# A change to a kernel

A Trainium2 kernel in raw Bass for eight cores. Each change is traced through the code before it is run; then its result is given, and at the end why.

## The inputs

From the reference program:

~~~python
kernel_name = 'mk_conv_preact_d2_conv_nchw96_61ad1a'
~~~

The reference program's inputs, by name, type and shape, before any split over the cores:

~~~text
x: float32 [2, 96, 96, 96]
L0_conv_W_in: float32 [96, 384]
L0_conv_b_in: float32 [384]
L0_conv_w_dw: float32 [192, 1, 3, 3]
L0_conv_b_dw: float32 [192]
L0_conv_A_log: float32 [768, 16]
L0_conv_Dp: float32 [768]
L0_conv_W_x: float32 [768, 38]
L0_conv_W_delta: float32 [6, 768]
L0_conv_b_delta: float32 [768]
L0_conv_ln_g: float32 [192]
L0_conv_ln_b: float32 [192]
L0_conv_W_out: float32 [192, 96]
L1_conv_xw: float32 [256, 96]
L1_conv_xb: float32 [256]
L1_conv_bcw: float32 [512, 96]
L1_conv_bcb: float32 [512]
L1_conv_dw: float32 [256, 96]
L1_conv_db: float32 [256]
L1_conv_yw: float32 [256, 256]
L1_conv_yb: float32 [256]
L1_conv_mw: float32 [256, 1024]
L1_conv_mb: float32 [256]
L1_conv_gw: float32 [256, 1024]
L1_conv_gb: float32 [256]
L1_conv_ow: float32 [96, 256]
L1_conv_ob: float32 [96]
~~~

## The kernel

This version passes the check below. Parts that the changes do not touch are left out, as marked.

~~~python
from contextlib import ExitStack
import concourse.bass as bass
from concourse import mybir
F32, F32R = mybir.dt.float32, mybir.dt.float32r
ALU = mybir.AluOpType
ACT = mybir.ActivationFunctionType
C, H, W = 96, 96, 96
L = H * W
D = 192
N = 16
EPS = 1e-5
BATCHES, CORES = 2, 8
QUARTERS = CORES // BATCHES
R4 = 4 * W
NR = L // R4
HH = H // 2
PW = W + 2
XR = 5
XB = (HH + 2) // XR
Z_EARLY = 3
SET_AT = {NR // 2 - 5: 0, NR // 2 - 2: 1}
T = 512
TB = T // 128
NCH = L // T
KT = 4 * D // 128
PAIRS = KT // 2
HALF = KT // 2
UC = 384
DTR, B0, C0, XC = 6, 32, 64, 80
LEAD = 7
DELTA_AT = {-1: 0, 2: 1, 4: 2, 6: 3, 8: 4, 10: 5}
def later(table, steps):
    return {at + steps: what for at, what in table.items()}
XDBL_AT, TURN_C_AT = {-4: 0}, {-3: 0}
ABS_EXP_AT, LOG_AT, FINISH_AT, DU_AT = (later(DELTA_AT, steps) for steps in (0, 1, 2, 3))
Y_OUT_AT = 1
STEPS = range(-N - LEAD - 1, (NCH + 1) * N)
ADD, TURN, STATS, RSTD, SHIFT, NORM, BACK, SCALE, GATE, OUT, RESIDUAL = 0, 0, 1, 1, 2, 2, 2, 3, 3, 4, 4
LATE = 0
LAST_LAG = RESIDUAL
IN_RING, N_RING, G_RING, LATE_RING = 4, 2, 3, 4
D_STEPS = (5, 7)
SC_RING = 8
H_RING, DBU_RING = 3, 3
LAT = 256
NPASS = LAT // 128
NDIR = 4
DIRS = (0, 2, 1, 3)
SW = 2 * R4
NS = L // SW
HRING, CRING = 6, 2
LQ = L // QUARTERS
PIECES = 6
TM = LQ // PIECES
YRING = 3
K_ID, K_REV, K_GM, K_MEAN, K_EPS, K_ONE = 0, 128, 256, 256 + C, 384 + C, 385 + C
K_END = K_ONE + 1
ARENA = 48000
IMAGE_PIECES = 6
FOLD_STEP = N - 1
ENGINES = 5
def vmamba_then_s6(nc, x, win, wdw, wdv, v192, wxp, alog, dp, wdel, wout, w1, b1, yw, yb, wt, bm, ow, ob, const, inner,
                   pick, out):
    ctx = ExitStack()
    with ctx:
        def sb(name, shape):
            return ctx.enter_context(nc.sbuf_tensor(name, shape, F32))
        def sem(name):
            return ctx.enter_context(nc.semaphore(name))
        u_d = nc.dram_tensor("u_d", [D, L], F32).ap()
        bc_d = nc.dram_tensor("bc_d", [2, N, T], F32).ap()
        z_d = nc.dram_tensor("z_d", [D, L], F32).ap()
        yf_d = nc.dram_tensor("yf_d", [D, L], F32).ap()
        yb_d = nc.dram_tensor("yb_d", [D, L], F32).ap()
        h_d = [nc.dram_tensor(f"h{ct}_d", [NDIR, 128, L], F32).ap() for ct in range(NPASS)]
        x1_d = nc.dram_tensor("x1_d", [2, C, L], F32).ap()
        mf_d = nc.dram_tensor("mf_d", [128, 8 * 2 * LAT], F32).ap()
        cst = sb("cst", [128, K_END])
        ident = cst[:, K_ID:K_ID + 128]
# ... lines 80 to 84 left out
        picked = ctx.enter_context(nc.sbuf_tensor("picked", [128, 2 * NDIR * PIECES], mybir.dt.uint32))
# ... lines 86 to 102 left out
        b1s = sb("b1s", [128, 8])
# ... lines 104 to 119 left out
        arena_at = nc.sbuf_base - 4 * ARENA
        def lay(at, sizes):
            out_ = []
            for n in sizes:
                out_.append(arena[:, at:at + n])
                at += n
            assert at <= ARENA, at
            return out_
        def part_at(name, at, shape):
            return nc.alloc_sbuf_tensor_at(name, shape, F32R, offset=arena_at + 4 * at).ap()
# ... lines 130 to 145 left out
        taps_hi, taps_lo = (part_at(f"taps_{i}", at_taps + i * 9 * 128, [C + 1, 9, 128]) for i in range(2))
        assert at_taps + 2 * 9 * 128 <= ARENA
        (dt, du, dbu, h, bb, ab, uu, ee, ww, ll, xd, ys, sc, f_wt, f_out) = lay(0, [
            2 * KT * T, 2 * KT * T, DBU_RING * KT * T, H_RING * KT * T, 4 * T, 2 * T, 2 * 4 * T,
            2 * T, 2 * T, 2 * T, T, PAIRS * T, SC_RING * UC, 2 * 2 * LAT, 2 * LAT])
        dt, du = (v.rearrange("p (q k t) -> p q k t", q=2, k=KT) for v in (dt, du))
        dbu = dbu.rearrange("p (q k t) -> p q k t", q=DBU_RING, k=KT)
        h = h.rearrange("p (q k t) -> p q k t", q=H_RING, k=KT)
        bb = bb.rearrange("p (q i t) -> p q i t", q=2, i=2)
        sc = sc.rearrange("p (q c) -> p q c", q=SC_RING)
        ab, ee, ww, ll = (v.rearrange("p (q t) -> p q t", q=2) for v in (ab, ee, ww, ll))
        uu = uu.rearrange("p (q j t) -> p q j t", q=2, j=4)
        ys = ys.rearrange("p (k t) -> p k t", k=PAIRS)
        f_wt = f_wt.rearrange("p (k m) -> p k m", k=2)
        (o_n, o_g, o_z) = lay(L, [N_RING * TB * D, G_RING * 2 * T, LATE_RING * 2 * T])
        (o_in,) = lay(27648, [IN_RING * 4 * T])
        o_in = o_in.rearrange("p (q i j t) -> p q i j t", q=IN_RING, i=2, j=2)
        o_n = o_n.rearrange("p (q b c) -> p q b c", q=N_RING, b=TB)
        o_g, o_z = (v.rearrange("p (q j t) -> p q j t", q=q, j=2) for v, q in ((o_g, G_RING), (o_z, LATE_RING)))
        second, l_0 = lay(0, [2 * L, 2 * L])
        l_av = [v.rearrange("p (i l) -> p i l", i=2) for v in (l_0, second)]
        l_a, l_v = (l_av[0][:, 0, :], l_av[1][:, 1, :]), (l_av[0][:, 1, :], l_av[1][:, 0, :])
        l_w, l_sg, l_t, l_h, l_cp, l_x = lay(4 * L, [8 * 128, 2 * R4, 2 * R4, HRING * SW, CRING * 2 * SW, 2 * R4])
        l_sg, l_t, l_x = (v.rearrange("p (q t) -> p q t", q=2) for v in (l_sg, l_t, l_x))
        l_h = l_h.rearrange("p (q t) -> p q t", q=HRING)
        l_cp = l_cp.rearrange("p (q i t) -> p q i t", q=CRING, i=2)
        l_w, l_x = l_w[0:C, :], l_x[0:C]
        PIECE, WEIGHTS = NDIR * TM, 8 * 2 * LAT
        at_first, at_tail = 2 * L, 4 * L + 8 * 128
        m_w, _, _, *early = lay(at_first, [WEIGHTS] * 3 + [PIECE] * 4)
        m_w = m_w.rearrange("p (k m) -> p k m", k=8)
        w_hi, w_lo = (part_at(f"w_{i}", at_first + (1 + i) * WEIGHTS, [128, 8, 2 * LAT]) for i in range(2))
        late = lay(0, [PIECE] * (PIECES + 2 * YRING - 4))
        *x_early, y_early = (v.rearrange("p (k t) -> p k t", k=NDIR) for v in early)
        late = [v.rearrange("p (k t) -> p k t", k=NDIR) for v in late]
        x_late, y0_late, y1_late = late[:PIECES - 3], late[PIECES - 3:PIECES - 3 + YRING - 1], late[-YRING:]
        m_x = [v[0:C] for v in (*x_early, *x_late)]
        m_y = [y_early, *y0_late], y1_late
        m_g, m_p = (v.rearrange("p (j t) -> p j t", j=2) for v in lay(at_tail, [2 * TM, 2 * TM]))
        at_y_hi, at_y_lo = at_tail + 4 * TM, len(late) * PIECE
        y_hi, y_lo = ([part_at(f"y_{i}_{q}", at + q * 2 * PIECE, [128, 2 * NDIR, TM]) for q in range(2)]
                      for i, at in enumerate((at_y_hi, at_y_lo)))
        assert at_y_hi + 4 * PIECE <= ARENA and at_y_lo + 4 * PIECE <= at_first
        c_weights = l_w[:, 3 * LAT:4 * LAT]
        x_hi, x_lo = (part_at(f"x_{i}", at_first + i * PIECE, [C, NDIR, TM]) for i in range(2))
        c_hi, c_lo = (part_at(f"c_{i}", at_first + 2 * PIECE + i * LAT, [C, LAT]) for i in range(2))
        assert 2 * PIECE + 2 * LAT <= WEIGHTS
        bank = [ctx.enter_context(nc.psum_tensor(f"bank{i}", [128, T], F32)) for i in range(8)]
        P, DA, Y, MIX = bank[0:2], bank[2:4], bank[4:7], bank[7]
        WB = bank[6:8]
        ZP = (bank[4:6], bank[6:8])
        TAP_GROUPS, TAP_BANKS = ((0, 4), (4, 8), (8, 9)), (bank[0], bank[1], bank[5])
# ... lines 198 to 268 left out
        post_sum = sem("post_sum")
        post_turned = sem("post_turned")
        post_stats = sem("post_stats")
        post_var = sem("post_var")
        post_ln = sem("post_ln")
        post_rstd = sem("post_rstd")
        post_shift = sem("post_shift")
        post_norm = sem("post_norm")
        post_back = sem("post_back")
        post_scaled = sem("post_scaled")
        post_gated = sem("post_gated")
        post_out = sem("post_out")
        x1_ready = sem("x1_ready")
        l1_weights_in = sem("l1_weights_in")
        l1_weights_scaled = sem("l1_weights_scaled")
        l1_bias_psum = sem("l1_bias_psum")
        l1_bias = sem("l1_bias")
        l1_zero = sem("l1_zero")
        l1_psum = sem("l1_psum")
        l1_gate = sem("l1_gate")
        l1_bgate = sem("l1_bgate")
        l1_v = sem("l1_v")
        l1_scanned = sem("l1_scanned")
        l1_columns_copied = sem("l1_columns_copied")
        l1_stored = [sem(f"l1_stored_{q}") for q in range(HRING)]
        x1_stored = sem("x1_stored")
        x1_columns_copied = sem("x1_columns_copied")
        x1_columns_stored = [sem(f"x1_columns_stored_{q}") for q in range(2)]
        merge_weights_in = sem("merge_weights_in")
        weight_high = sem("weight_high")
        weight_split = sem("weight_split")
        c_weight_high = sem("c_weight_high")
        c_weight_split = sem("c_weight_split")
        x1_high = sem("x1_high")
        x1_split = sem("x1_split")
        merge_in = [[sem(f"merge_in_{ct}_{p}") for p in range(PIECES)] for ct in range(NPASS)]
        merge_x1_in = [sem(f"merge_x1_in_{p}") for p in range(PIECES)]
        merge_c_psum = sem("merge_c_psum")
        merge_y = sem("merge_y")
        y_high = sem("y_high")
        y_split = sem("y_split")
        merge_psum = sem("merge_psum")
        merge_gate = sem("merge_gate")
# ... lines 312 to 315 left out
        def barrier(eng, index):
            eng.drain().then_inc(phase_done, 1)
            eng.wait_ge(phase_done, ENGINES * (index + 1))
        def wait(eng, semaphore, count):
            if count > 0:
                eng.wait_ge(semaphore, count)
        def is_state(g):
            return 0 <= g < NCH * N
        def piece(step, table):
            for m in (step // N + 1, (step + LEAD) // N + 1):
                if 0 <= m < NCH and step - (m - 1) * N in table:
                    return m, table[step - (m - 1) * N]
            return None
        def delta_bank(m, i):
            return DA[1] if m == 0 and i % 2 else MIX
        def u_of(m, pair):
            u = uu[:, m % 2]
            return (u[:, 0, :], u[:, 2, ::-1], u[:, 1, :])[pair].unsqueeze(1).broadcast_to([128, 2, T])
        def z_with(r):
            rest = NCH - Z_EARLY
            return range(Z_EARLY + rest * r // (NR // 2), Z_EARLY + rest * (r + 1) // (NR // 2))
        def conv_rows(r):
            return p_xp[:, 4 * r:4 * r + 6, :]
        def backward(v, s):
            return v[:, ::-1][:, s * SW:(s + 1) * SW]
        def columns(v, i, width, back=False):
            at = bass.ds(W - width - i * width if back else i * width, width)
            if len(v.shape) == 3:
                return v.rearrange("p i (h w) -> p i w h", w=W)[:, :, at, :]
            return v.rearrange("p (h w) -> p w h", w=W)[:, at, :]
# ... lines 346 to 357 left out
        def folded(c):
            return divmod(c - 1, NPASS + 1) if 1 <= c <= NDIR * (NPASS + 1) else None
        def in_slot(c):
            return IN_RING - 1 - c % IN_RING
        def turns(stages):
            for turn in range(NCH + LAST_LAG):
                for lag, stage in stages:
                    if 0 <= turn - lag < NCH:
                        stage(turn - lag)
        LOADS = 18
        block = ctx.enter_context(nc.Block())
        @block.sync
        def _(sp):
# ... lines 371 to 388 left out
            def store_z(c):
                at = bass.ds(c * T, T)
                sp.wait_ge(z_silu, 2 * (c + 1))
                sp.dma_start(z_d[0:128, at], p_z[:, c % 2, 0, :]).then_inc(z_stored[c % 2], 16)
                sp.dma_start(z_d[128:D, at], p_z[0:64, c % 2, 1, :]).then_inc(z_stored[c % 2], 16)
# ... lines 394 to 408 left out
            for r2 in range(NR // 4):
                for q in range(2):
# ... lines 411 to 413 left out
                    sp.wait_ge(silu_done, r + 1)
                    sp.dma_start(u_d[0:128, bass.ds(r * R4, R4)], p_us[:, q, :]).then_inc(u_stored[q], 16)
                    if r in SET_AT:
                        store_set(SET_AT[r])
            sp.wait_ge(sets_stored, 64)
            for q in range(2):
                sp.wait_ge(u_stored[q], 16 * NR // 4)
            for q in range(2):
                sp.wait_ge(z_stored[q], 32 * NCH // 2)
            barrier(sp, 0)
            def load_u(m):
                wait(sp, du_ready, KT * (m - 1))
                wait(sp, xdbl_psum, m - 1)
                wait(sp, d_added, 2 * (m - 1))
                u, fwd, bwd = uu[:, m % 2], bass.ds(m * T, T), bass.ds(L - T - m * T, T)
                for to, of in ((u[:, 0, :], u_d[0:128, fwd]), (u[0:64, 1, :], u_d[128:D, fwd]),
                               (u[:, 2, :], u_d[0:128, bwd]), (u[64:128, 3, :], u_d[128:D, bwd])):
                    sp.dma_start(to, of).then_inc(u_in[m % 2], 16)
            def store_b(m):
                sp.wait_ge(xdbl_copied, m + 1)
                sp.dma_start(bc_d[m % 2], xd[B0:B0 + N, :]).then_inc(B_stored, 16)
            def store_y(c):
                at = bass.ds(c * T, T)
                sp.wait_ge(y_copied, PAIRS * (c + 1))
                sp.dma_start(yf_d[0:128, at], ys[:, 0, :]).then_inc(y_stored, 16)
                sp.dma_start(yb_d[0:128, at], ys[:, 1, :]).then_inc(y_stored, 16)
                sp.dma_start(yf_d[128:D, at], ys[0:64, 2, :]).then_inc(y_stored, 16)
                sp.dma_start(yb_d[128:D, at], ys[64:128, 2, :]).then_inc(y_stored, 16)
            def spread_b(c, p):
                pair = c * (N // 2) + p
                sp.wait_ge(B_stored, 16 * (c + 1))
                wait(sp, dBu_ready, 4 * (pair - 1))
                sp.dma_start(bb[:, pair % 2, :, :], bc_d[c % 2, p * 2:p * 2 + 2, :].unsqueeze(0).broadcast_to([128, 2, T])) \
                    .then_inc(B_spread[pair % 2], 16)
            def load_merge_part(d):
                part = wt[d * LAT:(d + 1) * LAT, :].rearrange("(k p) m -> p k m", p=128)
                wait(sp, merge_bias_copied, d)
                sp.dma_start(f_wt, part).then_inc(merge_part_in, 16)
            def store_merge_part(d, ct):
                sp.wait_ge(merge_weight_copied, NPASS * d + ct + 1)
                sp.dma_start(mf_d[:, (2 * d + ct) * 2 * LAT:(2 * d + ct + 1) * 2 * LAT], f_out).then_inc(merge_weight_stored, 16)
# ... lines 455 to 471 left out
            def load_sums(c):
                at, q = bass.ds(post[c] * T, T), in_slot(c)
                wait(sp, post_turned, 2 * (c - IN_RING + 1))
                if post[c] in (0, NCH - 1):
                    sp.wait_ge(y_stored, 64 * NCH)
                back = bass.ds(L - T - post[c] * T, T)
                for i, (of, where) in enumerate(((yf_d, at), (yb_d, back))):
                    sp.dma_start(o_in[:, q, i, 0, :], of[0:128, where]).then_inc(post_in[q], 16)
                    sp.dma_start(o_in[0:64, q, i, 1, :], of[128:D, where]).then_inc(post_in[q], 16)
# ... lines 481 to 487 left out
            def load_later_sums(c):
                if c:
                    load_sums(c)
            def load_late(c):
                at, late = bass.ds(post[c] * T, T), c % LATE_RING
                wait(sp, post_gated, 2 * (c - LATE_RING + 1))
                sp.dma_start(o_z[:, late, 0, :], z_d[0:128, at]).then_inc(post_z_in[late], 16)
                sp.dma_start(o_z[0:64, late, 1, :], z_d[128:D, at]).then_inc(post_z_in[late], 16)
                sp.dma_start(xr[:, at], x[0, :, at]).then_inc(post_z_in[late], 16)
            turns([(ADD, load_later_sums), (LATE, load_late)])
            sp.dma_start(l_w, w1).then_inc(l1_weights_in, 16)
            barrier(sp, 2)
            sp.dma_start(x1_d[0], xr).then_inc(x1_stored, 16)
            for n, (ct, d, s) in enumerate(scans):
                for r in range(2 * n, 2 * n + 2) if n < NS else ():
                    sp.wait_ge(x1_columns_copied, r + 1)
                    sp.dma_start(x1_d[1, :, r * R4:(r + 1) * R4], l_x[:, r % 2, :]).then_inc(x1_columns_stored[r % 2], 16)
                sp.wait_ge(l1_scanned, n + 1)
                if n + 1 == first_half:
                    sp.wait_ge(merge_weight_stored, 16 * NPASS * NDIR)
                    sp.dma_start(m_w.rearrange("p k m -> p (k m)"), mf_d).then_inc(merge_weights_in, 16)
                sp.dma_start(h_d[ct][DIRS[d], :, s * SW:(s + 1) * SW], l_h[:, n % HRING, :]).then_inc(l1_stored[n % HRING], 16)
            for q in range(HRING):
                sp.wait_ge(l1_stored[q], len(scans) // HRING * 16)
            barrier(sp, 3)
            for m in range(PIECES):
# ... lines 514 to 518 left out
        def _(pool):
# ... lines 520 to 529 left out
            def times_u(m, pair):
                ks = slice(2 * pair, 2 * pair + 2)
                pool.wait_ge(dt_ready, KT * m + 2 * pair + 2)
                wait(pool, dBu_ready, 2 * N * (m - 1))
                pool.tensor_tensor(du[:, m % 2, ks, :], dt[:, m % 2, ks, :], u_of(m, pair), ALU.mult).then_inc(du_ready, 2)
            def keep_carry(g):
                n, slot = g % N, (g - 1) % H_RING
                last = h[:, slot:slot + 2, :, T - 1] if slot + 1 < H_RING else h[:, ::-2, :, T - 1]
                pool.wait_ge(scanned, KT * (g + 1))
                pool.tensor_copy(carry[:, n - 1:n + 1, :], last).then_inc(carry_kept, 2)
            def state(g):
                c, n = divmod(g, N)
                pair = g // 2
                if n % 2 == 0:
                    pool.wait_ge(B_spread[pair % 2], 16 * (pair // 2 + 1))
                b = bb[:, pair % 2, n % 2, :].unsqueeze(1).broadcast_to([128, HALF, T])
                for half in range(2):
                    ks = slice(half * HALF, (half + 1) * HALF)
                    pool.wait_ge(du_ready, KT * c + (half + 1) * HALF)
                    wait(pool, scanned, KT * (g - DBU_RING) + (half + 1) * HALF)
                    pool.tensor_tensor(dbu[:, g % DBU_RING, ks, :], du[:, c % 2, ks, :], b, ALU.mult).then_inc(dBu_ready, 1)
            for step in STEPS:
                if is_state(step - 1) and step % 2 == 0:
                    keep_carry(step - 1)
                if is_state(step + 1):
                    state(step + 1)
                if (made := piece(step, DU_AT)) and made[1] % 2:
                    times_u(made[0], made[1] // 2)
            barrier(pool, 1)
            def gate(c):
                pool.wait_ge(post_z_in[c % LATE_RING], 48 * (c // LATE_RING + 1))
                for j, n_ in halves:
                    pool.wait_ge(post_scaled, 2 * c + j + 1)
                    norm = o_g[0:n_, c % G_RING, j, :]
                    pool.tensor_tensor(norm, norm, o_z[0:n_, c % LATE_RING, j, :], ALU.mult).then_inc(post_gated, 1)
            turns([(GATE, gate)])
            barrier(pool, 2)
            for r in range(NR):
                wait(pool, x1_columns_stored[r % 2], 16 * (r // 2))
                pool.tensor_copy(l_x[:, r % 2, :].rearrange("p (w h) -> p w h", h=H), columns(xr, r, R4 // H)) \
                    .then_inc(x1_columns_copied, 1)
            rows_h = [of.rearrange("d m (q t) -> (d m q) t", t=TM) for of in h_d]
            rows_x = x1_d.rearrange("o c (q t) -> (o c q) t", t=TM)
            def gather(to, rows, column, arrived):
                numbers = bass.IndirectOffsetOnAxis(ap=picked[0:to.shape[0], column:column + 1], axis=0)
                pool.indirect_dma_start(to, None, rows, numbers).then_inc(arrived, 16)
            def gather_states(ct, s):
                wait(pool, y_split, 2 * NDIR * (s - YRING + 1))
                for k in range(NDIR):
                    gather(m_y[ct][s % YRING][:, k, :], rows_h[ct], s * NDIR + k, merge_in[ct][s])
            pool.wait_ge(l1_scanned, first_half)
            for q in range(HRING):
                pool.wait_ge(l1_stored[q], 16 * len(range(q, first_half, HRING)))
                wait(pool, x1_columns_stored[q % 2], 16 * (NR // 2))
            pool.wait_ge(x1_stored, 16)
            def gather_first_half(s):
                for d in range(NDIR):
                    gather(m_x[s][:, d, :], rows_x, (PIECES + s) * NDIR + d, merge_x1_in[s])
                gather_states(0, s)
            gather_first_half(0)
            barrier(pool, 3)
            gather_states(1, 0)
            for s in range(1, PIECES):
# ... lines 593 to 596 left out
        def _(act):
# ... lines 598 to 605 left out
            def group_std(i):
                act.wait_ge(group_psum, 2 * i + 2)
                act.activation(gn[:, 5:6], WB[0][0:C, 1:2], ACT.Sqrt, bias=eps[0:C, :]).then_inc(group_deviation, 1)
            group_std(0)
            act.preload_act_table(ACT.Silu)
# ... lines 611 to 614 left out
            act.activation(p_xp[0:C, HH + 1:H + 1, 1:W + 1], xr[:, HH * W:L].rearrange("c (h w) -> c h w", w=W), ACT.Identity,
                           scale=gn[:, 3:4], bias=gn[:, 4:5]).then_inc(padded_ready, 1)
            def silu_z(c):
                act.wait_ge(z_psum, c + 1)
                wait(act, z_stored[c % 2], 32 * (c // 2))
                for j, n_ in halves:
                    act.activation(p_z[0:n_, c % 2, j, :], ZP[c % 2][j][0:n_, :], ACT.Silu, bias=bzs[0:n_, j:j + 1]) \
                        .then_inc(z_silu, 1)
            def silu_set(set_):
                for half in range(2):
                    act.wait_ge(tap_added, set_ * 18 + 17 + half)
                    rows = p_ac[:, set_, half * HH // 2:(half + 1) * HH // 2, :]
                    act.activation(rows, rows, ACT.Silu, bias=vec[:, 7 - set_:8 - set_]).then_inc(sets_silu, 1)
            def high_rows(r):
                wait(act, conv_psum, r - 1)
                act.copy(x_rows_hi[r % 2], conv_rows(r)).then_inc(rows_high, 1)
            def copy_projection(i):
                act.wait_ge(projection_psum, i + 1)
                act.copy(p_x2[:, i // XB, i % XB * XR:(i % XB + 1) * XR, :],
                         bank[2 + i % 2][:, 0:XR * PW].rearrange("p (h w) -> p h w", w=PW)).then_inc(projection_copied, 1)
            for i in range(XB):
                copy_projection(i)
# ... lines 637 to 645 left out
            for r2 in range(NR // 4):
                for q in range(2):
# ... lines 648 to 652 left out
                    act.wait_ge(conv_psum, r2 * 2 + q + 1)
                    act.activation(p_us[:, q, :], bank[q][:, 0:R4], ACT.Silu, bias=vec[:, 6:7]).then_inc(silu_done, 1)
                    if r2 * 2 + q in SET_AT:
                        silu_set(SET_AT[r2 * 2 + q])
            barrier(act, 0)
            def copy_xdbl(m):
                act.wait_ge(xdbl_psum, m + 1)
                wait(act, delta_psum, KT * m)
                wait(act, B_stored, 16 * m)
                act.copy(xd[0:XC, :], MIX[0:XC, :]).then_inc(xdbl_copied, 1)
            def reverse_rest(m):
                act.wait_ge(u_in[m % 2], 64 * (m // 2 + 1))
                act.copy(uu[64:128, m % 2, 1, :], uu[64:128, m % 2, 3, ::-1]).then_inc(u_reversed, 1)
            def copy_c(m):
                act.wait_ge(C_turned_psum, m + 1)
                wait(act, y_scaled, TB * N * (m - 2))
                turned = MIX[:, 0:TB * C].rearrange("p (b n) -> p b n", b=TB)[:, :, C0:C0 + N]
                act.copy(cct[:, m % 3, :, :], turned).then_inc(C_turned, 1)
            def abs_of_delta(m, i):
                act.wait_ge(delta_psum, KT * m + i + 1)
                act.activation(ab[:, i % 2, :], delta_bank(m, i)[:, :], ACT.Abs).then_inc(abs_done, 1)
            def exp_of_abs(m, i):
                act.wait_ge(abs_done, KT * m + i + 1)
                act.activation(ee[:, i % 2, :], ab[:, i % 2, :], ACT.Exp, scale=-2.0).then_inc(exp_neg_done, 1)
            def minus_one_plus_exp(m, i):
                act.wait_ge(exp_neg_done, KT * m + i + 1)
                act.activation(ww[:, i % 2, :], ee[:, i % 2, :], ACT.Copy, bias=-1.0, scale=-1.0).then_inc(one_plus_exp, 1)
            def log_of_sum(m, i):
                act.wait_ge(one_plus_exp, KT * m + i + 1)
                act.activation(ll[:, i % 2, :], ww[:, i % 2, :], ACT.Ln, scale=-1.0).then_inc(ln_done, 1)
            def decay(g, k):
                c, n = divmod(g, N)
                act.wait_ge(dt_ready, KT * c + (KT if g == 0 else k + 1))
                wait(act, scanned, KT * g + k - 1)
                act.activation(DA[k % 2][:, :], dt[:, c % 2, k, :], ACT.Exp, scale=aneg[:, n * KT + k:n * KT + k + 1]) \
                    .then_inc(decay_ready, 1)
            def scale_block(g, b):
                c, n = divmod(g, N)
                use = TB * g + b
                if n == 0:
                    act.wait_ge(C_turned, c + 1)
                act.wait_ge(h_turned, use + 1)
                wait(act, y_added, use - SC_RING + 1)
                act.activation(sc[:, use % SC_RING, :], P[b % 2][:, 0:UC], ACT.Copy, scale=cct[:, c % 3, b, n:n + 1]) \
                    .then_inc(y_scaled, 1)
            def copy_y(c, pair):
                act.wait_ge(y_added, TB * N * (c + 1))
                act.wait_ge(d_added, 2 * (c + 1))
                wait(act, y_stored, 64 * c)
                act.copy(ys[:, pair, :], Y[pair][:, :]).then_inc(y_copied, 1)
            def copy_fold(c):
                d, ct = folded(c)
                if ct < NPASS:
                    act.wait_ge(merge_weight_psum, NPASS * d + ct + 1)
                    wait(act, merge_weight_stored, 16 * (NPASS * d + ct))
                    act.copy(f_out, MIX[:, :]).then_inc(merge_weight_copied, 1)
                else:
                    act.wait_ge(merge_bias_psum, d + 1)
                    act.copy(bsum[:, d, :], MIX[:, 0:4]).then_inc(merge_bias_copied, 1)
# ... lines 712 to 747 left out
            def one_over_deviation(c):
                act.wait_ge(post_var, TB * (c + 1))
                act.activation(rs[:, c % 2, :], tm[:, c % 2, :, 1], ACT.Ln, bias=eps).then_inc(post_ln, 1)
                act.wait_ge(post_ln, c + 1)
                act.activation(rs[:, c % 2, :], rs[:, c % 2, :], ACT.Exp, scale=-0.5).then_inc(post_rstd, 1)
            def normalise(c):
                act.wait_ge(post_shift, c + 1)
                wait(act, post_back, 2 * (c - N_RING + 1))
                for b in range(TB):
                    act.activation(o_n[:, c % N_RING, b, :], bank[c % 2 * 2 + b // 2][:, b % 2 * D:(b % 2 + 1) * D], ACT.Identity,
                                   bias=nm[:, c % 2, b:b + 1], scale=rs[:, c % 2, b:b + 1]).then_inc(post_norm, 1)
            def scale_norm(c):
                wait(act, post_out, c - G_RING + 1)
                for j, n_ in halves:
                    act.wait_ge(post_back, 2 * c + j + 1)
                    act.activation(o_g[0:n_, c % G_RING, j, :], bank[4 + j][0:n_, :], ACT.Identity,
                                   bias=vec[0:n_, 4 + j:5 + j], scale=vec[0:n_, 2 + j:3 + j]).then_inc(post_scaled, 1)
            turns([(NORM, normalise), (SCALE, scale_norm), (RSTD, one_over_deviation)])
            act.preload_act_table(ACT.Sqrt)
            barrier(act, 2)
            group_std(1)
            act.preload_act_table(ACT.Sigmoid)
            act.wait_ge(l1_bias, 1)
            def gates(ct, r):
                i, at = ct * NR + r, slice(r * R4, (r + 1) * R4)
                psum = bank[i % 2 * 3]
                act.wait_ge(l1_psum, 3 * i + 1)
                act.activation(l_a[ct][:, at], psum[:, 0:R4], ACT.Sigmoid, bias=nb1[:, ct:ct + 1], scale=-1.0)
                wait(act, l1_bgate, i - 1)
                act.activation(l_sg[:, i % 2, :], psum[:, 0:R4], ACT.Sigmoid, bias=b1s[:, ct:ct + 1]).then_inc(l1_gate, 1)
            def copy_columns(ct, d, s):
                n = copy_of[ct, d, s]
                act.wait_ge(l1_v, (ct + 1) * NR)
                act.wait_ge(l1_gate, (ct + 1) * NR)
                if n >= CRING:
                    act.wait_ge(l1_scanned, turn_of[copies[n - CRING]] + 1)
                act.copy(l_cp[:, n % CRING, :, :].rearrange("p i (w h) -> p i w h", h=H),
                         columns(l_av[ct], s, SW // H, d == 3)).then_inc(l1_columns_copied, 1)
            for r in range(NR):
                gates(0, r)
            gates(1, 0)
            gates(1, 1)
            for s in range(NS):
                copy_columns(0, 2, s)
                copy_columns(0, 3, s)
                for r in range(2 * s + 2, 2 * s + 4):
                    if r < NR:
                        gates(1, r)
            for s in range(NS):
                for d in (2, 3):
                    copy_columns(1, d, s)
# ... lines 799 to 803 left out
            def high_x(m):
                act.wait_ge(merge_x1_in[m], 16 * NDIR)
                wait(act, merge_c_psum, 2 * NDIR * m)
                act.copy(x_hi, m_x[m]).then_inc(x1_high, 1)
            high_x(0)
            barrier(act, 3)
            def high_part(m):
                wait(act, merge_psum, 4 * (m - 1))
                for n, (ct, k) in enumerate(parts):
                    act.wait_ge(merge_y, 2 * NDIR * m + n + 1)
                    act.copy(y_hi[m % 2][:, n, :], m_y[ct][m % YRING][:, k, :]).then_inc(y_high, 1)
# ... lines 815 to 826 left out
        def _(dve):
# ... lines 828 to 847 left out
            group_norm(0)
            dve.tensor_scalar(wzs[:, :], wz[:, :], gn[:, 3:4], None, ALU.mult).then_inc(z_weights, 1)
            dve.wait_ge(pads_zeroed, 1)
            dve.tensor_scalar(p_xp[0:C, 1:HH + 1, 1:W + 1], xr[:, 0:HH * W].rearrange("c (h w) -> c h w", w=W), gn[:, 3:4],
                              gn[:, 4:5], ALU.mult, ALU.add).then_inc(padded_ready, 1)
            dve.wait_ge(z_bias_psum, 1)
            dve.tensor_tensor(bzs[:, 0:1], WB[1][:, 0:1], vec[:, 0:1], ALU.add)
# ... lines 855 to 863 left out
            for set_ in range(2):
                dve.wait_ge(projection_copied, XB * (set_ + 1))
                for tap in range(9):
                    for half in range(2):
# ... lines 868 to 870 left out
                        if tap == 0:
                            dve.tensor_scalar(rows, moved, taps[:, set_, 0:1], None, ALU.mult).then_inc(tap_added, 1)
                        else:
                            dve.wait_ge(tap_added, set_ * 18 + (tap - 1) * 2 + half + 1)
# ... lines 875 to 893 left out
            def finish_softplus(m, i):
                item = KT * m + i
                dve.wait_ge(one_plus_exp, item + 1)
                dve.wait_ge(softplus_added, 3 * (item + 1))
                wait(dve, decay_ready, KT * N * (m - 1))
                wait(dve, du_ready, KT * (m - 1))
                dve.scalar_tensor_tensor(dt[:, m % 2, i, :], ww[:, i % 2, :], 1.0, delta_bank(m, i)[:, :], ALU.add, ALU.add) \
                    .then_inc(dt_ready, 1)
            def scan(g, k):
                n = g % N
                dve.wait_ge(decay_ready, KT * g + k + 1)
                dve.wait_ge(dBu_ready, 2 * g + k // HALF + 1)
                if k == 0:
                    wait(dve, h_turned, TB * (g - H_RING + 1))
                    wait(dve, carry_kept, (g - H_RING) // 2 * 2 + 2)
                dve.tensor_tensor_scan(h[:, g % H_RING, k, :], DA[k % 2][:, :], dbu[:, g % DBU_RING, k, :], carry[:, n, k:k + 1],
                                       ALU.mult, ALU.add).then_inc(scanned, 1)
            for g in STEPS:
                for k in range(KT):
# ... lines 913 to 917 left out
            def add_ways(c):
                q = in_slot(c)
                dve.wait_ge(post_in[q], 64 * (c // IN_RING + 1))
                for j, n_ in halves:
                    forward, backward_ = o_in[0:n_, q, 0, j, :], o_in[0:n_, q, 1, j, ::-1]
                    dve.tensor_tensor(forward, forward, backward_, ALU.add).then_inc(post_sum, 1)
            def token_statistics(c):
                q = c % 2
                for b in range(TB):
                    dve.wait_ge(post_turned, 2 * c + b // 2 + 1)
                    dve.bn_stats(st[:, b, :], bank[q * 2 + b // 2][:, b % 2 * D:(b % 2 + 1) * D]).then_inc(post_stats, 1)
                for b in range(TB):
                    dve.wait_ge(post_stats, TB * c + b + 1)
                    dve.bn_aggr(tm[:, q, b, :], st[:, b, :]).then_inc(post_var, 1)
            def shift(c):
                dve.wait_ge(post_rstd, c + 1)
                wait(dve, post_norm, TB * (c - 1))
                dve.scalar_tensor_tensor(nm[:, c % 2, :], tm[:, c % 2, :, 0], -1.0, rs[:, c % 2, :], ALU.mult, ALU.mult) \
                    .then_inc(post_shift, 1)
            def add_residual(c):
                x1 = xr[:, post[c] * T:(post[c] + 1) * T]
                dve.wait_ge(post_out, c + 1)
                dve.wait_ge(post_z_in[c % LATE_RING], 48 * (c // LATE_RING + 1))
                dve.tensor_tensor(x1, bank[6 + c % 2][0:C, :], x1, ALU.add).then_inc(x1_ready, 1)
            def statistics(c):
                dve.wait_ge(x1_ready, c + 1)
                dve.bn_stats(bnst[:, c * 6:(c + 1) * 6], xr[:, post[c] * T:(post[c] + 1) * T])
            turns([(SHIFT, shift), (ADD, add_ways), (STATS, token_statistics), (RESIDUAL, add_residual), (RESIDUAL, statistics)])
            barrier(dve, 2)
            group_norm(1)
            dve.wait_ge(l1_weights_in, 16)
            dve.tensor_scalar(l_w, l_w, gn[:, 3:4], None, ALU.mult).then_inc(l1_weights_scaled, 1)
            dve.wait_ge(l1_bias_psum, 1)
            dve.tensor_tensor(b1s[:, :], b1t[:, :], WB[1][:, 0:8], ALU.subtract)
            dve.drain()
            dve.tensor_scalar(nb1[:, :], b1s[:, 0:2], -1.0, None, ALU.mult).then_inc(l1_bias, 1)
            dve.memset(zero[:, :], 0.0).then_inc(l1_zero, 1)
            dve.wait_ge(l1_zero, 1)
            def inputs(ct, r):
                i, at = ct * NR + r, slice(r * R4, (r + 1) * R4)
                _, b_psum, x_psum = bank[i % 2 * 3:i % 2 * 3 + 3]
                dve.wait_ge(l1_gate, i + 1)
                dve.wait_ge(l1_psum, 3 * i + 2)
                dve.scalar_tensor_tensor(l_t[:, i % 2, :], b_psum[:, 0:R4], b1s[:, 4 + ct:5 + ct],
                                         l_sg[:, i % 2, :], ALU.add, ALU.mult).then_inc(l1_bgate, 1)
                dve.wait_ge(l1_bgate, i + 1)
                dve.wait_ge(l1_psum, 3 * i + 3)
                dve.scalar_tensor_tensor(l_v[ct][:, at], x_psum[:, 0:R4], b1s[:, 2 + ct:3 + ct],
                                         l_t[:, i % 2, :], ALU.add, ALU.mult).then_inc(l1_v, 1)
            def scan(ct, d, s):
                n, at = turn_of[ct, d, s], slice(s * SW, (s + 1) * SW)
                before = turn_of[ct, d, s - 1] if s else None
                wait(dve, l1_stored[n % HRING], 16 * (n // HRING))
                wait(dve, l1_scanned, max(n - 1, before + 1 if s else 0))
                start = l_h[:, before % HRING, SW - 1:SW] if s else zero[:, :]
                if d < 2:
                    dve.wait_ge(l1_v, ct * NR + 2 * (s + 1) if d == 0 else (ct + 1) * NR)
                    a, v = ((backward(w, s) if d else w[:, at]) for w in (l_a[ct], l_v[ct]))
                else:
                    c = copy_of[ct, d, s]
                    dve.wait_ge(l1_columns_copied, c + 1)
                    a, v = (l_cp[:, c % CRING, i, ::-1 if d == 3 else 1] for i in ((0, 1) if ct == 0 else (1, 0)))
                dve.tensor_tensor_scan(l_h[:, n % HRING, :], a, v, start, ALU.mult, ALU.add).then_inc(l1_scanned, 1)
            for s in range(NS):
                inputs(0, 2 * s)
                inputs(0, 2 * s + 1)
                scan(0, 0, s)
            dve.wait_ge(x1_stored, 16)
            dve.wait_ge(x1_columns_copied, NR)
            for s in range(NS):
                inputs(1, 2 * s)
# ... lines 989 to 997 left out
            for d in range(NDIR):
                wait(dve, merge_bias, d)
                dve.tensor_tensor(bmf[:, :], bsum[:, d, :], bmf[:, :] if d else bmt[:, :], ALU.add).then_inc(merge_bias, 1)
            for i in range(2 * NDIR):
                dve.wait_ge(weight_high, i + 1)
# ... lines 1003 to 1006 left out
            def low_x(m):
                dve.wait_ge(x1_high, m + 1)
                wait(dve, merge_c_psum, 2 * NDIR * m)
                dve.tensor_tensor(x_lo, m_x[m], x_hi.bitcast(F32), ALU.subtract).then_inc(x1_split, 1)
            low_x(0)
            barrier(dve, 3)
            def low_part(m, n):
                ct, k = parts[n]
                dve.wait_ge(y_high, 2 * NDIR * m + n + 1)
                dve.tensor_tensor(y_lo[m % 2][:, n, :], m_y[ct][m % YRING][:, k, :], y_hi[m % 2][:, n, :].bitcast(F32),
                                  ALU.subtract).then_inc(y_split, 1)
            def times_c(m):
                for n, (ct, k) in enumerate(parts):
                    y, use = m_y[ct][m % YRING][:, k, :], 2 * NDIR * m + n
                    dve.wait_ge(merge_in[ct][m], 16 * NDIR)
                    dve.wait_ge(merge_c_psum, use + 1)
                    dve.scalar_tensor_tensor(y, bank[5 + use % 3][:, 0:TM], b1s[:, 6 + ct:7 + ct], y,
                                             ALU.add, ALU.mult).then_inc(merge_y, 1)
                    if n >= 2:
                        low_part(m, n - 2)
                low_part(m, 2 * NDIR - 2)
                low_part(m, 2 * NDIR - 1)
            def close(m):
                dve.wait_ge(merge_out_psum, m + 1)
                x_ = m_x[m][:, 0, :]
                dve.scalar_tensor_tensor(x_, bank[4][0:C, 0:TM], obt[:, 0:1], x_, ALU.add, ALU.add).then_inc(merge_out, 1)
            times_c(0)
            for m in range(PIECES):
# ... lines 1035 to 1039 left out
                for j in range(2):
                    dve.wait_ge(merge_gate, 2 * m + j + 1)
                    dve.wait_ge(merge_psum, 4 * m + 2 * j + 2)
                    dve.scalar_tensor_tensor(m_p[:, j, :], bank[2 * j + 1][:, 0:TM], bmf[:, j:j + 1], m_g[:, j, :],
                                             ALU.add, ALU.mult).then_inc(merge_prod, 1)
            close(PIECES - 1)
            barrier(dve, 4)
        @block.tensor
        def _(pe):
            def group_norm(i):
                pe.wait_ge(stats_mean, i + 1)
                pe.matmul(WB[0][0:C, 0:1], gmask, mv[:, 0:1], start=True, stop=True).then_inc(group_psum, 1)
                pe.wait_ge(group_spread, i + 1)
                pe.matmul(WB[0][0:C, 1:2], gmask, gn[:, 2:3], start=True, stop=True).then_inc(group_psum, 1)
# ... lines 1054 to 1058 left out
            def spread_taps():
                pe.wait_ge(conv_weights_in, 48)
                pe.wait_ge(row_set, 1)
                for (first, last), to in zip(TAP_GROUPS, TAP_BANKS):
                    pe.matmul(to[0:C + 1, 0:(last - first) * 128], one_row[0:1, 0:C + 1],
                              tap_row[:, first:last, :].rearrange("p t d -> p (t d)"), start=True, stop=True) \
                        .then_inc(taps_spread, 1)
            def project_z(c):
                pe.wait_ge(z_bias, 1)
                pe.wait_ge(conv_weights_ready, 3)
                wait(pe, z_silu, 2 * (c - 1))
                at = slice(c * T, (c + 1) * T)
                pe.matmul(ZP[c % 2][0][:, :], wzs[:, 0:128], xr[:, at], start=True, stop=True)
                pe.matmul(ZP[c % 2][1][0:64, :], wzs[:, 128:D], xr[:, at], start=True, stop=True).then_inc(z_psum, 1)
# ... lines 1073 to 1109 left out
            def start_xdbl(m):
                wait(pe, dt_ready, KT * m)
                pe.wait_ge(u_in[m % 2], 64 * (m // 2 + 1))
                pe.matmul(MIX[0:XC, :], wx[:, 0, 0, :], uu[:, m % 2, 0, :], start=True, stop=False)
            def add_to_xdbl(m):
                pe.matmul(MIX[0:XC, :], wx[:, 0, 2, :], uu[:, m % 2, 2, ::-1], start=False, stop=False)
            def finish_xdbl(m):
                pe.wait_ge(u_reversed, m + 1)
                pe.matmul(MIX[0:XC, :], wx[:, 0, 1, :], uu[:, m % 2, 1, :], start=False, stop=True).then_inc(xdbl_psum, 1)
            def turn_c(m):
                pe.wait_ge(xdbl_copied, m + 1)
                for b in range(TB):
                    mm = pe.transpose(MIX[:, b * C:(b + 1) * C], xd[0:C, b * 128:(b + 1) * 128], cst[0:C, K_ID:K_ID + C])
                mm.then_inc(C_turned_psum, 1)
            def delta(m, i):
                pe.wait_ge(C_turned, m + 1)
                wait(pe, dt_ready, KT * m + i - (1 if m == 0 else 0))
                if i == 0:
                    folds_copied(m - 2)
                pe.matmul(delta_bank(m, i)[:, :], wdl[:, i * 128:(i + 1) * 128], xd[0:97, :], start=True, stop=True) \
                    .then_inc(delta_psum, 1)
            def start_fold(c):
                d, ct = folded(c)
                pe.wait_ge(yw_in, 16)
                pe.wait_ge(merge_part_in, 16 * (d + 1))
                pe.wait_ge(C_turned, min(c + 3, NCH))
                if ct < NPASS:
                    pe.matmul(MIX[:, :], f_yw[:, 0, ct * 128:ct * 128 + 128], f_wt[:, 0, :], start=True, stop=False)
            def finish_fold(c):
                d, ct = folded(c)
                if ct < NPASS:
                    pe.matmul(MIX[:, :], f_yw[:, 1, ct * 128:ct * 128 + 128], f_wt[:, 1, :], start=False, stop=True) \
                        .then_inc(merge_weight_psum, 1)
                else:
                    for i in range(4):
                        for j in range(2):
                            mm = pe.matmul(MIX[:, i:i + 1], f_wt[:, j, i * 128:(i + 1) * 128], ybt[:, j:j + 1],
                                           start=(j == 0), stop=(j == 1))
                    mm.then_inc(merge_bias_psum, 1)
            def folds_copied(c):
                if folded(c):
                    d, ct = folded(c)
                    wait(pe, merge_weight_copied, NPASS * d + min(ct + 1, NPASS))
                    wait(pe, merge_bias_copied, d + (ct == NPASS))
            def add_skip(c, j):
                pe.wait_ge(u_in[c % 2], 64 * (c // 2 + 1))
                n_ = halves[j][1]
                pe.matmul(Y[2 * j][0:n_, :], dg[0:n_, j, 0:n_], uu[0:n_, c % 2, j, :], start=False, stop=True, skip_group_check=True) \
                    .then_inc(d_added, 1)
            def add_to_delta(m, i, made, part):
                pe.wait_ge(made, KT * m + i + 1)
                pe.matmul(delta_bank(m, i)[:, :], ident, part[:, i % 2, :], start=False, stop=True, skip_group_check=True) \
                    .then_inc(softplus_added, 1)
            def turn(to, of, first):
                return pe.matmul(to, of, ident, start=first, stop=True, is_transpose=True, skip_group_check=True)
            def turn_h(g, b):
                pe.wait_ge(scanned, KT * (g + 1))
                wait(pe, y_scaled, TB * g + b - 1)
                at = slice(b * 128, (b + 1) * 128)
                for k in range(KT):
                    to = P[b % 2][:, k // 2 * 128:(k // 2 + 1) * 128]
                    mm = turn(to, h[:, g % H_RING, k, at], k == 0)
                mm.then_inc(h_turned, 1)
            def add_block(g, b):
                c, n = divmod(g, N)
                use = TB * g + b
                pe.wait_ge(y_scaled, use + 1)
                for pair in range(PAIRS):
                    if n == 0 and b == 0:
                        wait(pe, y_copied, PAIRS * (c - 1) + pair + 1 if c else 0)
                    mm = turn(Y[pair][:, b * 128:(b + 1) * 128], sc[:, use % SC_RING, pair * 128:(pair + 1) * 128],
                              n == 0 and b == 0)
                mm.then_inc(y_added, 1)
# ... lines 1183 to 1214 left out
            def over_channels(to, w, v):
                pe.matmul(to, w[0], v[:, 0, :], start=True, stop=False)
                return pe.matmul(to, w[1], v[0:64, 1, :], start=False, stop=True)
# ... lines 1218 to 1230 left out
            def turn_back(c):
                pe.wait_ge(post_norm, TB * (c + 1))
                wait(pe, post_scaled, 2 * c)
                for j, n_ in halves:
                    for b in range(TB):
                        mm = turn(bank[4 + j][0:n_, b * 128:(b + 1) * 128], o_n[:, c % N_RING, b, j * 128:j * 128 + n_], b == 0)
                    mm.then_inc(post_back, 1)
            def project_out(c):
                pe.wait_ge(post_gated, 2 * (c + 1))
                wait(pe, x1_ready, c - 1)
                over_channels(bank[6 + c % 2][0:C, :], w_out, o_g[:, c % G_RING]).then_inc(post_out, 1)
            turns([(OUT, project_out), (TURN, turn_sums), (BACK, turn_back)])
            barrier(pe, 2)
            group_norm(1)
            pe.wait_ge(l1_weights_scaled, 1)
            def gate_bias():
                for j in range(8):
                    mm = pe.matmul(WB[1][:, j:j + 1], l_w[:, j * 128:(j + 1) * 128], gn[:, 0:1], start=True, stop=True)
                mm.then_inc(l1_bias_psum, 1)
            for ct in range(NPASS):
                for r in range(NR):
                    i = ct * NR + r
                    if i == 2:
                        gate_bias()
                    wait(pe, l1_gate, i - 1)
                    wait(pe, l1_v, i - 1)
                    for j, part in enumerate((0, 2, 1)):
                        w = 2 * part + ct
                        pe.matmul(bank[i % 2 * 3 + j][:, 0:R4], l_w[:, w * 128:(w + 1) * 128],
                                  xr[:, r * R4:(r + 1) * R4], start=True, stop=True).then_inc(l1_psum, 1)
            barrier(pe, 3)
            pe.wait_ge(weight_split, 2 * NDIR)
            pe.wait_ge(c_weight_split, 1)
            def project_c(m, first, last):
                pe.wait_ge(x1_split, m + 1)
                for n in range(first, last):
                    ct, k = parts[n]
                    d, use = DIRS.index(k), 2 * NDIR * m + n
                    hi, lo = (w[:, ct * 128:(ct + 1) * 128] for w in (c_hi, c_lo))
                    xh, xl = (v[:, d, ::-1 if d % 2 else 1] for v in (x_hi, x_lo))
                    wait(pe, merge_y, use - 2)
                    for i, (w, x_) in enumerate(((hi, xh), (hi, xl), (lo, xh))):
                        mm = pe.matmul(bank[5 + use % 3][:, 0:TM], w, x_, start=(i == 0), stop=(i == 2))
                    mm.then_inc(merge_c_psum, 1)
            def mix(m, j):
                wait(pe, merge_prod if j % 2 else merge_gate, 2 * (m - 1) + j // 2 + 1)
                col = (LAT if j % 2 == 0 else 0) + (j // 2) * 128
                for n, (ct, k) in enumerate(parts):
                    hi, lo = (w[:, 2 * k + ct, col:col + 128] for w in (w_hi, w_lo))
                    yh, yl = y_hi[m % 2][:, n, :], y_lo[m % 2][:, n, :]
                    if j == 0:
                        pe.wait_ge(y_split, 2 * NDIR * m + n + 1)
                    for i, (w, y) in enumerate(((hi, yh), (hi, yl), (lo, yh))):
                        mm = pe.matmul(bank[j][:, 0:TM], w, y, start=(n + i == 0), stop=(n == 2 * NDIR - 1 and i == 2))
                mm.then_inc(merge_psum, 1)
            def project(m):
                pe.wait_ge(merge_prod, 2 * m + 2)
                wait(pe, merge_out, m)
                for j in range(2):
                    mm = pe.matmul(bank[4][0:C, 0:TM], owt[:, j, :], m_p[:, j, :], start=(j == 0), stop=(j == 1))
                mm.then_inc(merge_out_psum, 1)
# ... lines 1292 to 1302 left out
def kernel(**inputs):
# ... lines 1304 to 1309 left out
    def tiles(a, n):
        out = np.zeros((n * 128,), f)
        out[:a.shape[0]] = a
        return out.reshape(n, 128).T
# ... lines 1314 to 1372 left out
    args = [nc.dram_tensor(name, a.shape, _mybir.dt.from_np(a.dtype), kind="ExternalInput").ap()
            for name, a in feeds[0].items()]
    y = nc.dram_tensor("out_0", (1, C, LQ), F32, kind="ExternalOutput").ap()
# ... lines 1376 to 1380 left out
~~~

## The check

Each version is built for the chip and then run in the instruction-level simulator with its race detector on. The run must end, and the outputs must be finite and agree with the reference within bounds. A version can fail by a data race, a semaphore race, a deadlock, NaN or inf, wrong values, a read of memory that it has not written, or a refusal by the build. The simulator fills memory that was never written with NaN and refuses most reads of bytes that still belong to an earlier tile.

## Change 1, to the kernel above

~~~diff
--- before.py
+++ after.py
@@ -55,7 +55,7 @@
 YRING = 3
 K_ID, K_REV, K_GM, K_MEAN, K_EPS, K_ONE = 0, 128, 256, 256 + C, 384 + C, 385 + C
 K_END = K_ONE + 1
-ARENA = 48000
+ARENA = 48640
 IMAGE_PIECES = 6
 FOLD_STEP = N - 1
 ENGINES = 5
@@ -165,8 +165,8 @@
         second, l_0 = lay(0, [2 * L, 2 * L])
         l_av = [v.rearrange("p (i l) -> p i l", i=2) for v in (l_0, second)]
         l_a, l_v = (l_av[0][:, 0, :], l_av[1][:, 1, :]), (l_av[0][:, 1, :], l_av[1][:, 0, :])
-        l_w, l_sg, l_t, l_h, l_cp, l_x = lay(4 * L, [8 * 128, 2 * R4, 2 * R4, HRING * SW, CRING * 2 * SW, 2 * R4])
-        l_sg, l_t, l_x = (v.rearrange("p (q t) -> p q t", q=2) for v in (l_sg, l_t, l_x))
+        l_w, l_sg, l_t, l_h, l_cp, l_x, l_b = lay(4 * L, [8 * 128, 2 * R4, 2 * R4, HRING * SW, CRING * 2 * SW, 2 * R4, 2 * R4])
+        l_sg, l_t, l_x, l_b = (v.rearrange("p (q t) -> p q t", q=2) for v in (l_sg, l_t, l_x, l_b))
         l_h = l_h.rearrange("p (q t) -> p q t", q=HRING)
         l_cp = l_cp.rearrange("p (q i t) -> p q i t", q=CRING, i=2)
         l_w, l_x = l_w[0:C, :], l_x[0:C]
@@ -287,6 +287,7 @@
         l1_psum = sem("l1_psum")
         l1_gate = sem("l1_gate")
         l1_bgate = sem("l1_bgate")
+        l1_second_t = sem("l1_second_t")
         l1_v = sem("l1_v")
         l1_scanned = sem("l1_scanned")
         l1_columns_copied = sem("l1_columns_copied")
@@ -568,6 +569,10 @@
                 wait(pool, x1_columns_stored[r % 2], 16 * (r // 2))
                 pool.tensor_copy(l_x[:, r % 2, :].rearrange("p (w h) -> p w h", h=H), columns(xr, r, R4 // H)) \
                     .then_inc(x1_columns_copied, 1)
+            for i in range(NR, 2 * NR):
+                pool.wait_ge(l1_gate, i + 1)
+                pool.wait_ge(l1_v, i - 1)
+                pool.tensor_tensor(l_t[:, i % 2, :], l_b[:, i % 2, :], l_sg[:, i % 2, :], ALU.mult).then_inc(l1_second_t, 1)
             rows_h = [of.rearrange("d m (q t) -> (d m q) t", t=TM) for of in h_d]
             rows_x = x1_d.rearrange("o c (q t) -> (o c q) t", t=TM)
             def gather(to, rows, column, arrived):
@@ -773,7 +778,11 @@
                 psum = bank[i % 2 * 3]
                 act.wait_ge(l1_psum, 3 * i + 1)
                 act.activation(l_a[ct][:, at], psum[:, 0:R4], ACT.Sigmoid, bias=nb1[:, ct:ct + 1], scale=-1.0)
-                wait(act, l1_bgate, i - 1)
+                wait(act, l1_bgate, min(i - 1, NR))
+                wait(act, l1_second_t, i - 1 - NR)
+                if ct == 1:
+                    act.wait_ge(l1_psum, 3 * i + 2)
+                    act.activation(l_b[:, i % 2, :], bank[i % 2 * 3 + 1][:, 0:R4], ACT.Identity, bias=b1s[:, 5:6])
                 act.activation(l_sg[:, i % 2, :], psum[:, 0:R4], ACT.Sigmoid, bias=b1s[:, ct:ct + 1]).then_inc(l1_gate, 1)
             def copy_columns(ct, d, s):
                 n = copy_of[ct, d, s]
@@ -956,11 +965,15 @@
             def inputs(ct, r):
                 i, at = ct * NR + r, slice(r * R4, (r + 1) * R4)
                 _, b_psum, x_psum = bank[i % 2 * 3:i % 2 * 3 + 3]
-                dve.wait_ge(l1_gate, i + 1)
-                dve.wait_ge(l1_psum, 3 * i + 2)
-                dve.scalar_tensor_tensor(l_t[:, i % 2, :], b_psum[:, 0:R4], b1s[:, 4 + ct:5 + ct],
-                                         l_sg[:, i % 2, :], ALU.add, ALU.mult).then_inc(l1_bgate, 1)
-                dve.wait_ge(l1_bgate, i + 1)
+                if ct == 0:
+                    dve.wait_ge(l1_gate, i + 1)
+                    dve.wait_ge(l1_psum, 3 * i + 2)
+                    dve.scalar_tensor_tensor(l_t[:, i % 2, :], b_psum[:, 0:R4], b1s[:, 4 + ct:5 + ct],
+                                             l_sg[:, i % 2, :], ALU.add, ALU.mult).then_inc(l1_bgate, 1)
+                if ct == 0:
+                    dve.wait_ge(l1_bgate, i + 1)
+                else:
+                    dve.wait_ge(l1_second_t, r + 1)
                 dve.wait_ge(l1_psum, 3 * i + 3)
                 dve.scalar_tensor_tensor(l_v[ct][:, at], x_psum[:, 0:R4], b1s[:, 2 + ct:3 + ct],
                                          l_t[:, i % 2, :], ALU.add, ALU.mult).then_inc(l1_v, 1)
~~~

### Trace

1. The hunks in order:
   - `ARENA` goes from 48000 to 48640 elements per partition.
   - `l_b` is added at the end of the `lay(4 * L, ...)` list: 2 slots of R4 = 384.
   - Semaphore `l1_second_t` is added.
   - Pool gets a loop for i = 24..47 after its column copies and before its gathers: `l_t = l_b * l_sg`, incrementing `l1_second_t`.
   - ACT `gates`: the wait on `l1_bgate` is capped at NR, a wait on `l1_second_t` is added, and for ct = 1 an Identity activation moves the second PSUM bank into `l_b`.
   - DVE `inputs`: for ct = 1 the product into `l_t` goes, and the waits on `l1_gate`, on `l1_psum` 3i+2 and on `l1_bgate` go with it. A wait on `l1_second_t` r+1 takes their place.

2. Space. The list starts at 4L = 36864. Then 1024 gives 37888 (`l_sg`), 768 gives 38656 (`l_t`), 768 gives 39424 (`l_h`), 4608 gives 44032 (`l_cp`), 3072 gives 47104 (`l_x`), 768 gives 47872 (`l_b`), and 768 gives 48640. `assert at <= ARENA` holds with equality. The arena is now 194560 bytes per partition, 2560 more than before. The Trainium skill puts usable SBUF at about 208 KiB, which leaves about 18,300 bytes for the resident tensors. Many of those are declared in lines left out (80 to 119), so the total cannot be formed. The visible shapes (`cst` 1544 bytes, `wdl` at least 3072, `f_yw` 2048, small ones elsewhere) suggest about 14 KiB. A small risk stays here.

3. Does moving the arena's end break `arena_at = nc.sbuf_base - 4 * ARENA`? The same constant is used both ways, and 2560 bytes is a multiple of 128, so the `part_at` addresses move consistently if the arena is the last allocation at that point, which the expression already presumed.

4. Does `l_b` share bytes with another live tile? In the merge phase `at_tail` is 37888, `m_g` and `m_p` reach 39424, and `y_hi` is 4 * 1536 long, ending at 45568. The scan-phase list ends at 47616. `l_b` starts at 47872, clear of both. The conv layouts lie behind earlier barriers. `l_x` keeps its place.

5. Arithmetic. PE writes j = 1 with part 2, so w = 4 + ct, and its bias was `b1s[:, 4 + ct:5 + ct]`. For ct = 1 that is column 5, which ACT now uses in `bias=b1s[:, 5:6]`. The bank read is `bank[i % 2 * 3 + 1]`, the same as the old `b_psum`. The product with `l_sg` is the same value, formed on Pool. `b1s` is written before `l1_bias`, on which ACT waits before its first gate.

6. Legality. Pool reads and writes SBUF only. ACT may read PSUM. All shapes are [128, 384] fp32. Identity is cheap filler in every table set by the Trainium skill, so the preloaded Sigmoid set is no obstacle.

7. ACT slot reuse, first trips. i = 24 (slot 0): `min(23, 24)` = 23 on `l1_bgate`, so DVE's product at i = 22 has read `l_sg[0]`. i = 25: 24, so i = 23 is done. i = 26: `l1_second_t` 1, so Pool's i = 24 has read `l_b[0]` and `l_sg[0]`. Middle, i = 36: 11, which is Pool's i = 34. Last, i = 47: 22, which is Pool's i = 45. Each is exactly the previous user of the slot. `l1_bgate` ends at 24, so the capped wait is met.

8. Does `l1_gate` cover the new `l_b` write? The increment sits on the `l_sg` activation that follows it. ACT's queue is strict FIFO, and the increment fires on completion of the later instruction. The `l_a` write in front has the same relation to its readers. Pool's `pool.wait_ge(l1_gate, i + 1)` therefore sees both operands.

9. `l_t`. Pool at i = 24 waits for `l1_v` 23, so DVE's i = 22 has read slot 0. At i = 26 it waits for 25, the read at i = 24. At i = 47 it waits for 46, the read at i = 45. DVE reads after `l1_second_t` r+1, which is Pool's i = 24 + r. Both directions are ordered.

10. The DVE waits taken away for ct = 1. `l1_gate` i+1 follows from `l1_second_t` r+1 through Pool, so a scan that reads `l_a[1]` after `l1_v` is still behind ACT. `l1_psum` 3i+2 is now awaited by ACT, the reader of that bank, and DVE keeps 3i+3 for `x_psum`.

11. PSUM. PE at i+2 overwrites bank j = 1 after `l1_gate` i+1, which is after ACT's Identity read, and overwrites j = 2 after `l1_v` i+1. ACT reads banks 0 and 1 (or 3 and 4), DVE reads bank 2 (or 5). While PE writes j = 2, ACT may read j = 0 or 1, a different bank. No two engines share a bank unordered.

12. `l_v[1]` starts at arena 0, where `xr` appears to lie given the DVE waits on `x1_stored` and `x1_columns_copied`. Those waits remain, and PE's read of row r precedes 3i+3. Pool's new loop does not touch `xr`.

13. Deadlock: Pool now stays in its loop until `l1_gate` 48 and `l1_v` 46 before gathering. The column copies come first. Copy r = 23 needs column store r = 21, issued by SP at n = 10 after ten ct = 0 scans, and nothing there needs ct = 1. DVE then passes `x1_columns_copied` 24. Pool i = 24 needs gate 25 and `l1_v` 23, and ACT's `gates(1, 0)` needs `l1_bgate` 23 and PE's i = 24, which needs gate 23 and `l1_v` 23. All arrive.

14. Middle of that chain: ACT at i = 28 needs Pool i = 26, which needs gate 27 (earlier on ACT) and `l1_v` 25, DVE's `inputs(1, 0)`. The old wait, `l1_bgate` 27, needed DVE to be at i = 26, so this wait by itself asks less of DVE now. The `copy_columns` calls among these gates wait, from the third on, for counts of `l1_scanned` that end at DVE scans of ct = 0 and take in any ct = 1 scans before them. DVE's added dependency for row r is Pool, which asks only for gates already demanded and for `l1_v` two rows back. DVE lines 989 to 997 are left out, but the order they give is not made tighter.

15. Does anything before the end of the ct = 1 inputs need Pool's gathers? DVE's scans need `l1_stored`, from SP, and SP at `first_half` waits for `merge_weight_stored`. The first gather consumer, `high_x(0)`, comes after ACT's gates and copies. The gathers are only delayed, and keep their own `first_half` waits. No cycle shows.

16. `l1_second_t` has one incrementing engine, Pool, one step at a time, with monotone waits. The printed semaphores and the unseen ones should stay well under 256.

17. Weighing: no race, cycle or wrong operand was found. The riskiest new access is Pool's read of `l_b` against ACT's rewrite two rows on, closed by `wait(act, l1_second_t, i - 1 - NR)`. The residual risk is the unseen SBUF total. The forecast is a pass.

Verdict before the run: it passes the check (chance of passing: 90 in 100).

### Result

The version passed the check. It also gave the right result on a Trainium2 chip.

## Why change 1 passed

A near version failed with a semaphore race:

~~~text
SemaphoreRace: Pool (I-3811) increments semaphore 206:l1_bgate from 24 to 25 and is not ordered after DVE (I-22258)'s wait for it >= 24, which can be met by DVE (I-22256) (incremented it to 24) and also by this update: on hardware the wait may pass after either.
~~~

From that version to this one:

~~~diff
--- before.py
+++ after.py
@@ -288,4 +288,5 @@
         l1_gate = sem("l1_gate")
         l1_bgate = sem("l1_bgate")
+        l1_second_t = sem("l1_second_t")
         l1_v = sem("l1_v")
         l1_scanned = sem("l1_scanned")
@@ -572,5 +573,5 @@
                 pool.wait_ge(l1_gate, i + 1)
                 pool.wait_ge(l1_v, i - 1)
-                pool.tensor_tensor(l_t[:, i % 2, :], l_b[:, i % 2, :], l_sg[:, i % 2, :], ALU.mult).then_inc(l1_bgate, 1)
+                pool.tensor_tensor(l_t[:, i % 2, :], l_b[:, i % 2, :], l_sg[:, i % 2, :], ALU.mult).then_inc(l1_second_t, 1)
             rows_h = [of.rearrange("d m (q t) -> (d m q) t", t=TM) for of in h_d]
             rows_x = x1_d.rearrange("o c (q t) -> (o c q) t", t=TM)
@@ -778,5 +779,6 @@
                 act.wait_ge(l1_psum, 3 * i + 1)
                 act.activation(l_a[ct][:, at], psum[:, 0:R4], ACT.Sigmoid, bias=nb1[:, ct:ct + 1], scale=-1.0)
-                wait(act, l1_bgate, i - 1)
+                wait(act, l1_bgate, min(i - 1, NR))
+                wait(act, l1_second_t, i - 1 - NR)
                 if ct == 1:
                     act.wait_ge(l1_psum, 3 * i + 2)
@@ -969,5 +971,8 @@
                     dve.scalar_tensor_tensor(l_t[:, i % 2, :], b_psum[:, 0:R4], b1s[:, 4 + ct:5 + ct],
                                              l_sg[:, i % 2, :], ALU.add, ALU.mult).then_inc(l1_bgate, 1)
-                dve.wait_ge(l1_bgate, i + 1)
+                if ct == 0:
+                    dve.wait_ge(l1_bgate, i + 1)
+                else:
+                    dve.wait_ge(l1_second_t, r + 1)
                 dve.wait_ge(l1_psum, 3 * i + 3)
                 dve.scalar_tensor_tensor(l_v[ct][:, at], x_psum[:, 0:R4], b1s[:, 2 + ct:3 + ct],
~~~

The risky place is the change of hands over `l_t` and `l_sg` between row 23, whose product DVE makes, and row 24, whose product Pool makes. Pool at i = 24 waits for `l1_gate` 25 and `l1_v` 23. Both can be met once DVE has finished i = 22, so nothing orders Pool's first product after DVE's product for i = 23.

In the near version that product ended in `.then_inc(l1_bgate, 1)`. DVE's `dve.wait_ge(l1_bgate, i + 1)` at i = 23 asks for 24. The message says either DVE I-22256 or Pool I-3811 can supply it. If Pool counts first, DVE may read `l_t` slot 1 before its own product is there.

`.then_inc(l1_second_t, 1)` keeps this version right. `l1_bgate` now has DVE as its only incrementer and stops at 24, hence `min(i - 1, NR)`. `l1_second_t` has only Pool, counted from 1 by `r + 1` and `i - 1 - NR`. The rule, taken from the message: where all increments are of 1, as here, a counting wait that has to prove its increments is sound only if every increment that it does not count is ordered after it or after the increments that it counts.

The trace in hindsight. The forecast was right. Steps 7 and 16 decide it: "`l1_bgate` ends at 24" and "one incrementing engine, Pool". Steps 9 and 10 close the `l_t` and DVE sides.

Step 2 is false in "`cst` 1544 bytes": `K_ONE` is 385 + 96 = 481, so `K_END` is 482 and a row takes 1928 bytes. Its "about 14 KiB" is a guess over left-out lines. The pass settles that the resident tensors fit.

Step 3 rests on the unseen order of allocation, step 12 on where `xr` lies, step 14 on left-out DVE lines, and step 16 on unseen semaphores. The build and the run settle those doubts for this version. Step 16's "well under 256" is not supported: the message numbers `l1_bgate` 206, and the printed code declares 44 more semaphores after it in the near version, so if the numbers rise in order of declaration the last ones lie close to 256. Only the accepted build shows that they fit.

No step says why Pool could not simply go on counting on `l1_bgate`.

To carry over. When half of a loop's work moves to another engine, check whether both engines increment one semaphore, and whether the new engine's first increment is ordered after the old engine's last increments or after the waits that count them. If it is ordered after neither, add a wait that orders it so, or use a separate semaphore with its own count base, as here.
